# A change to a kernel

A Trainium2 kernel in raw Bass. Each change is traced through the code before it is run; then its result is given, and at the end why.

## The inputs

From the reference program:

~~~python
kernel_name = 'mk_rec_standalone_d1_rec_r8_ef249e'
_drawn_inputs = setup_inputs
def setup_inputs(seed: int=0):
    np.random.seed(seed)
    _w = jnp.asarray
    def _rec_inputs():
        import jax
        import jax.numpy as jnp
        _rk = jax.random.key(seed)
        r_q = -9.80646e-05 + 1.00041 * jax.random.normal(jax.random.fold_in(_rk, 1), (2048, 128), jnp.float32)
        r_k = -9.97791e-05 + 0.999858 * jax.random.normal(jax.random.fold_in(_rk, 2), (2048, 200, 128), jnp.float32)
        r_mask = jax.random.randint(jax.random.fold_in(_rk, 3), (2048, 200), 0, 2, jnp.int32)
        return (r_q, r_k, r_mask)
    r_q, r_k, r_mask = _rec_inputs()
    def _L0_rec_setup():
        import jax, jax.numpy as jnp
        import numpy as np
        B, L, D, H = (512, 200, 128, 64)
        NEG = -1000000000.0
        key = jax.random.key(seed)
        ks = jax.random.split(key, 6)
        q = jax.random.normal(ks[0], (B, D), dtype=jnp.float32)
        k = jax.random.normal(ks[1], (B, L, D), dtype=jnp.float32)
        mask = jax.random.randint(ks[2], (B, L), 0, 2, dtype=jnp.int32)
        W1 = jax.random.normal(ks[3], (4 * D, H), dtype=jnp.float32) * (1.0 / np.sqrt(4 * D))
        b1 = jnp.zeros((H,), dtype=jnp.float32)
        alpha = jnp.full((1,), 0.25, dtype=jnp.float32)
        W2 = jax.random.normal(ks[4], (H, 1), dtype=jnp.float32) * (1.0 / np.sqrt(H))
        b2 = jnp.zeros((1,), dtype=jnp.float32)
        return {'q': q, 'k': k, 'mask': mask, 'W1': W1, 'b1': b1, 'alpha': alpha, 'W2': W2, 'b2': b2}
    _L0_rec_all = _L0_rec_setup()
    _L0_rec_in = {k: v for k, v in _L0_rec_all.items() if k in ('W1', 'b1', 'alpha', 'W2', 'b2')}
    del _L0_rec_all
    return {'r_q': r_q, 'r_k': r_k, 'r_mask': r_mask, 'L0_rec_W1': _L0_rec_in['W1'], 'L0_rec_b1': _L0_rec_in['b1'], 'L0_rec_alpha': _L0_rec_in['alpha'], 'L0_rec_W2': _L0_rec_in['W2'], 'L0_rec_b2': _L0_rec_in['b2']}
def setup_inputs(seed=0):
    import zlib
    import numpy as np
    out = dict(_drawn_inputs(seed))
    spreads = {'L0_rec_b1': (0.0, 0.275)}
    factors = {}
    for name, (base, spread) in spreads.items():
        noise = np.random.default_rng([zlib.crc32(name.encode()), seed]).standard_normal(out[name].shape)
        drawn = base * np.exp(spread * noise) if base else spread * noise
        out[name] = jnp.asarray(drawn.astype(out[name].dtype))
    for name, factor in factors.items():
        out[name] = (out[name] * factor).astype(out[name].dtype)
    return out
~~~

## The kernel

This version passes the check below.

~~~python
from contextlib import ExitStack
import concourse.bass as bass
from concourse import mybir
F32 = mybir.dt.float32
I32 = mybir.dt.int32
ALU = mybir.AluOpType
ACT = mybir.ActivationFunctionType
AX_X = mybir.AxisListType.X
P = 128
B, L, D, H = 2048, 200, 128, 64
SUB = 16
KP = P // SUB
J = L // KP
TILES = B // SUB
GT = 4
GB = GT * SUB
GROUPS = TILES // GT
SLOTS = 8
LAG = 5
PAIRS = SUB // 2
PHASES = 4
BATCH = 4
BATCHES = [(j, min(j + BATCH, J)) for j in range(0, J, BATCH)]
NB = len(BATCHES)
QUADS = 4
QP = P // QUADS
HALF_Q = QP // 2
NEG = -1000000000.0
JV = 10
POOL_CUTS = [JV] + [JV + (J - JV) * q // (PHASES - 1) for q in range(PHASES)]
EVEN, ODD = (NB + 1) // 2, NB // 2
def ge(eng, sem, value):
    if not isinstance(value, int) or value > 0:
        eng.wait_ge(sem, value)
def run_steps(eng, step):
    for s in range(SLOTS):
        step(0, s)
    with eng.Fori(1, TILES // SLOTS - 1) as it:
        for s in range(SLOTS):
            step(it, s)
    for n in range(TILES - SLOTS, TILES + LAG + 1):
        step(n // SLOTS, n % SLOTS)
def tile_at(it, s, back=0):
    at = s - back
    return it * SLOTS + at, at % SLOTS, it * (SLOTS // GT) + at // GT, at % GT
def round_of(it, s, back=0):
    return it + (s - back) // SLOTS
def inside(n, least, end):
    return not isinstance(n, int) or least <= n < end
def attention_pooling(nc, r_q, r_k, r_mask, W1, b1, alpha, W2, b2, out):
    k_tiles = r_k.rearrange("(n b) (i j) d -> n (b i) (j d)", b=SUB, i=KP)
    mask_rows = r_mask.rearrange("(g s c w) l -> g c s w l", s=GT, c=QUADS, w=SUB // QUADS)
    out_rows = out.rearrange("(g s p) d -> g p s d", s=GT, p=SUB)
    probs_dram = nc.dram_tensor("probs_scratch", [2, P, L], F32, kind="Internal").ap()
    probs_tiles = probs_dram.rearrange("x (c h s w) (i j) -> x h s c (w i) j", c=QUADS, h=2, s=GT, i=KP)[:, 0]
    with ExitStack() as ctx:
        def sb(name, shape, dt=F32):
            return ctx.enter_context(nc.sbuf_tensor(name, shape, dt))
        def ps(name, shape):
            return ctx.enter_context(nc.psum_tensor(name, shape, F32))
        def sem(name):
            return ctx.enter_context(nc.semaphore(name))
        keys = sb("keys", [P, SLOTS, J * D])
        keysT = sb("keysT", [P, 2, J * P])
        weff = sb("weff", [P, 2, SUB, H])
        weff_q = sb("weff_q", [P, SUB, H])
        hidden = sb("hidden", [P, 2, PAIRS // 2, L])
        act = sb("act", [P, 2, PAIRS // 2, L])
        masks = sb("masks", [P, 2, L], I32)
        masked = sb("masked", [P, 2, L], I32)
        logits = sb("logits", [P, L])
        expd = sb("expd", [P, L])
        probs = sb("probs", [P, 2, L])
        probs_k = sb("probs_k", [P, 2, GT, J])
        pool_w = sb("pool_w", [P, 2, J - JV, SUB])
        parts = sb("parts", [P, 2, D])
        products = sb("products", [P, JV * D])
        parts_v = sb("parts_v", [P, 2, D])
        pooled = sb("pooled", [SUB, 2, GT * D])
        neg_max = sb("neg_max", [P, 1])
        exp_sum = sb("exp_sum", [P, 1])
        inv_sum = sb("inv_sum", [P, 1])
        ident = sb("ident", [P, P])
        own_b = sb("own_b", [P, SUB])
        quad_b = sb("quad_b", [P, SUB])
        neg = sb("neg", [P, L])
        q_sb = sb("q_sb", [P, B // P, D])
        qT = sb("qT", [P, B])
        w1 = sb("w1", [P, 4, H])
        wq_f = sb("wq_f", [P, H])
        wk_f = sb("wk_f", [P, H])
        wp_f = sb("wp_f", [P, H])
        wsum = sb("wsum", [P, 2, H])
        al = sb("al", [P, 1])
        sgn2 = sb("sgn2", [P, 1])
        sgn = sb("sgn", [P, 1])
        b1c = sb("b1c", [P, 1])
        b1s = sb("b1s", [P, 1])
        b2c = sb("b2c", [P, 1])
        w2c = sb("w2c", [P, 1])
        w2win = sb("w2win", [P, 2 * HALF_Q - 2])
        bias = sb("bias", [P, B // 2])
        trP = [ps(f"trP{x}", [P, BATCH * P]) for x in range(2)]
        hP = [ps(f"hP{x}", [P, 512]) for x in range(2)]
        scoreP = ps("scoreP", [P, 512])
        partP = ps("partP", [P, 512])
        pooledP = ps("pooledP", [P, 512])
        keys_in = [sem(f"keys_in{x}") for x in range(SLOTS)]
        mask_in = [sem(f"mask_in{x}") for x in range(2)]
        params_in = sem("params_in")
        consts_done = sem("consts_done")
        consts_base = sem("consts_base")
        zeroed = sem("zeroed")
        fold = sem("fold")
        qT_trans = sem("qT_trans")
        qT_done = sem("qT_done")
        bias_mm = sem("bias_mm")
        setup_done = sem("setup_done")
        trans_done = sem("trans_done")
        keysT_even = sem("keysT_even")
        keysT_odd = sem("keysT_odd")
        products_done = sem("products_done")
        parts_v_done = sem("parts_v_done")
        weffq_done = sem("weffq_done")
        weff_done = sem("weff_done")
        main_done = sem("main_done")
        hidden_done = sem("hidden_done")
        act_done = sem("act_done")
        score_done = sem("score_done")
        logits_read = sem("logits_read")
        mask_ready = sem("mask_ready")
        logits_masked = sem("logits_masked")
        max_done = sem("max_done")
        exp_done = sem("exp_done")
        inv_done = sem("inv_done")
        probs_done = sem("probs_done")
        probs_out = sem("probs_out")
        probs_in = [sem(f"probs_in{x}") for x in range(2 * GT)]
        poolw_done = sem("poolw_done")
        part_done = sem("part_done")
        parts_done = sem("parts_done")
        pooled_done = sem("pooled_done")
        pooled_moved = sem("pooled_moved")
        out_done = [sem(f"out_done{x}") for x in range(2)]
        PARAMS = 9 * 16
        CONSTS = 4 + QUADS + 2
        block = ctx.enter_context(nc.Block())
        @block.sync
        def _(sp):
            def load_keys(n, s):
                sp.dma_start(keys[:, s, :], k_tiles[n]).then_inc(keys_in[s], 16)
            def load_mask(g, x):
                for c in range(QUADS):
                    sp.dma_start(masks[QP * c:QP * c + HALF_Q, x, :],
                                 mask_rows[g, c]).then_inc(mask_in[x], 16)
            sp.dma_start(w1[:], W1.rearrange("(c p) h -> p c h", p=P)).then_inc(params_in, 16)
            sp.dma_start(al[:], alpha.rearrange("(a b) -> a b", b=1).broadcast_to([P, 1])).then_inc(params_in, 16)
            sp.dma_start(b2c[:], b2.rearrange("(a b) -> a b", b=1).broadcast_to([P, 1])).then_inc(params_in, 16)
            for r in range(2):
                sp.dma_start(b1c[H * r:H * r + H, :], b1.rearrange("(a b) -> a b", b=1)).then_inc(params_in, 16)
                sp.dma_start(w2c[H * r:H * r + H, :], W2).then_inc(params_in, 16)
            q_v = r_q.rearrange("(t p) d -> p t d", p=P)
            load_keys(0, 0)
            for h in range(2):
                sp.dma_start(q_sb[:, 8 * h:8 * h + 8, :], q_v[:, 8 * h:8 * h + 8, :]).then_inc(params_in, 16)
            for n in range(1, SLOTS):
                load_keys(n, n)
                if n == 2:
                    sp.wait_ge(zeroed, 1)
                    load_mask(0, 0)
                    load_mask(1, 1)
            def step(it, s):
                n = tile_at(it, s)[0]
                if s % GT == 2 and inside(n, GT, TILES - GT):
                    g, x = tile_at(it, s)[2] + 1, (s // GT + 1) % 2
                    ge(sp, mask_ready, g - 1)
                    sp.wait_ge(zeroed, 1)
                    load_mask(g, x)
                if inside(n, LAG, TILES - SLOTS + LAG):
                    ge(sp, products_done, n - LAG + 1)
                    ge(sp, part_done, n - LAG + 1)
                    load_keys(n - LAG + SLOTS, (s - LAG) % SLOTS)
                if (s - LAG - 1) % GT == GT - 1 and inside(n, LAG + GT, TILES + LAG + 1):
                    g, x = tile_at(it, s, LAG + 1)[2], (s - LAG - 1) % SLOTS // GT
                    ge(sp, pooled_moved, g + 1)
                    sp.dma_start(out_rows[g], pooled[:, x, :].rearrange("p (s d) -> p s d", s=GT)
                                 ).then_inc(out_done[x], 16)
            run_steps(sp, step)
            for x in range(2):
                sp.wait_ge(out_done[x], 16 * (GROUPS // 2))
        @block.gpsimd
        def _(pool):
            g_ = nc.gpsimd
            g_.memset(ident[:], 0.0).then_inc(consts_base, 1)
            g_.memset(own_b[:], 1.0).then_inc(consts_base, 1)
            g_.memset(quad_b[:], 0.0).then_inc(consts_base, 1)
            g_.memset(neg[:], NEG).then_inc(consts_done, 1)
            pool.wait_ge(consts_base, 3)
            g_.affine_select(out=ident[:], in_=ident[:], compare_op=ALU.not_equal, fill=1.0, base=0,
                             pattern=[[-1, P]], channel_multiplier=1).then_inc(consts_done, 1)
            g_.affine_select(out=own_b[:], in_=own_b[:], compare_op=ALU.is_ge, fill=0.0, base=0,
                             pattern=[[-KP, SUB]], channel_multiplier=1).then_inc(consts_base, 1)
            pool.wait_ge(consts_base, 4)
            g_.affine_select(out=own_b[:], in_=own_b[:], compare_op=ALU.is_ge, fill=0.0, base=KP - 1,
                             pattern=[[KP, SUB]], channel_multiplier=-1).then_inc(consts_done, 1)
            for c in range(QUADS):
                if c:
                    pool.wait_ge(consts_base, 4 + c)
                g_.affine_select(out=quad_b[:], in_=quad_b[:], compare_op=ALU.not_equal, fill=1.0,
                                 base=-QP * c, pattern=[[-1, SUB]], channel_multiplier=1
                                 ).then_inc(consts_base if c < QUADS - 1 else consts_done, 1)
            pool.wait_ge(setup_done, 1)
            def weights(n, x):
                if isinstance(n, int):
                    q_n = qT[:, n * SUB:(n + 1) * SUB]
                else:
                    q_n = qT[:, bass.ds(n * SUB, SUB)]
                ge(pool, weff_done, n)
                g_.tensor_tensor(weff_q[:], q_n.unsqueeze(2).broadcast_to([P, SUB, H]),
                                 wp_f[:].unsqueeze(1).broadcast_to([P, SUB, H]), ALU.mult
                                 ).then_inc(weffq_done, 1)
                ge(pool, weffq_done, n + 1)
                ge(pool, main_done, (n - 1) * PHASES)
                g_.tensor_tensor(weff[:, x, :, :], weff_q[:], wk_f[:].unsqueeze(1).broadcast_to([P, SUB, H]),
                                 ALU.add).then_inc(weff_done, 1)
            weights(0, 0)
            def step(it, s):
                n = tile_at(it, s)[0]
                if inside(n, LAG, TILES + LAG):
                    m, ms, _, sg = tile_at(it, s, LAG)
                    x = ms // GT % 2
                    pool.wait_ge(probs_in[GT * x + sg], (round_of(it, s, LAG) + 1) * 16)
                    ge(pool, part_done, m - 1)
                    g_.tensor_tensor(pool_w[:, ms % 2, :, :],
                                     probs_k[:, x, sg, JV:J].unsqueeze(2).broadcast_to([P, J - JV, SUB]),
                                     own_b[:].unsqueeze(1).broadcast_to([P, J - JV, SUB]), ALU.mult
                                     ).then_inc(poolw_done, 1)
                if inside(n, 0, TILES - 1):
                    weights(n + 1, (s + 1) % 2)
            run_steps(pool, step)
        @block.scalar
        def _(act_e):
            a_ = nc.scalar
            act_e.wait_ge(setup_done, 1)
            def hidden_pairs(n, s, q):
                ge(act_e, main_done, n * PHASES + q + 1)
                for k in range(2):
                    u = 2 * q + k
                    a, v = u // (PAIRS // 2), u % (PAIRS // 2)
                    if v == 0:
                        ge(act_e, act_done, 2 * n + a - 1)
                    if isinstance(n, int):
                        bias_u = bias[:, n * PAIRS + u:n * PAIRS + u + 1]
                    else:
                        bias_u = bias[:, bass.ds(n * PAIRS + u, 1)]
                    a_.activation(hidden[:, a, v, :], hP[q % 2][:, k * L:(k + 1) * L], ACT.Identity,
                                  bias=bias_u).then_inc(hidden_done, 1)
            def move_batch(n, s, b):
                if b == 0:
                    ge(act_e, main_done, (n - 1) * PHASES)
                ge(act_e, trans_done, n * NB + b + 1)
                j0, j1 = BATCHES[b]
                a_.activation(keysT[:, s % 2, j0 * P:j1 * P], trP[(s * NB + b) % 2][:, 0:(j1 - j0) * P],
                              ACT.Copy).then_inc(keysT_even, 1)
            for b in range(0, NB, 2):
                move_batch(0, 0, b)
            def step(it, s):
                n = tile_at(it, s)[0]
                if inside(n, LAG + 1, TILES + LAG + 1):
                    m, ms, _, _ = tile_at(it, s, LAG + 1)
                    ge(act_e, part_done, m + 1)
                    ge(act_e, pooled_done, m - 1)
                    a_.activation(parts[:, ms % 2, :], partP[:, 0:D], ACT.Copy).then_inc(parts_done, 1)
                for q in range(PHASES):
                    if inside(n, 0, TILES - 1):
                        move_batch(n + 1, (s + 1) % SLOTS, 2 * q)
                    scored = s % GT == 0 and inside(n, GT, TILES + 1)
                    g, x = tile_at(it, s, GT)[2], (s // GT + 1) % 2
                    if q == 2 and scored:
                        ge(act_e, poolw_done, (g - 1) * GT)
                        ge(act_e, products_done, (g - 1) * GT)
                        ge(act_e, probs_done, g + 1)
                        act_e.dma_start(probs_dram[x], probs[:, x, :]).then_inc(probs_out, 16)
                    t = q + 1 if s % GT == 1 else 0
                    if (q == 3 and scored) or (t in range(1, GT) and inside(n, GT, TILES + GT)):
                        g, x = tile_at(it, s, GT)[2], (s // GT + 1) % 2
                        if t == 0:
                            ge(act_e, probs_out, (g + 1) * 16)
                        act_e.dma_start(probs_k[:, x, t, :], probs_tiles[x, t]
                                        ).then_inc(probs_in[GT * x + t], 16)
                    if q == 1 and scored:
                        ge(act_e, max_done, g + 1)
                        ge(act_e, probs_done, g)
                        a_.activation(expd[:], logits[:], ACT.Exp, bias=neg_max[:], accum_out=exp_sum[:]
                                      ).then_inc(exp_done, 1)
                    if inside(n, 0, TILES):
                        hidden_pairs(n, s, q)
                    if q == 2 and (s - LAG - 1) % GT == GT - 1 and inside(n, LAG + GT, TILES + LAG + 1):
                        _, ms, g, _ = tile_at(it, s, LAG + 1)
                        x = ms // GT % 2
                        ge(act_e, pooled_done, (g + 1) * GT)
                        ge(act_e, out_done[x], round_of(it, s, LAG + 1) * 16)
                        a_.activation(pooled[:, x, :], pooledP[0:SUB, :], ACT.Copy).then_inc(pooled_moved, 1)
            run_steps(act_e, step)
        @block.vector
        def _(dve):
            v_ = nc.vector
            v_.memset(scoreP[:], 0.0)
            v_.memset(partP[:], 0.0)
            v_.memset(w2win[:], 0.0).then_inc(fold, 1)
            v_.memset(masks[:].rearrange("p a l -> p (a l)"), 0).then_inc(zeroed, 1)
            dve.wait_ge(params_in, PARAMS)
            v_.tensor_scalar(sgn2[:], al[:], 1.0, 2.0, ALU.is_le, ALU.mult).then_inc(fold, 1)
            v_.tensor_tensor(wsum[:, 0, :], w1[:, 0, :], w1[:, 2, :], ALU.add).then_inc(fold, 1)
            v_.tensor_tensor(wsum[:, 1, :], w1[:, 1, :], w1[:, 2, :], ALU.subtract).then_inc(fold, 1)
            dve.wait_ge(fold, 4)
            v_.tensor_scalar(sgn[:], sgn2[:], 1.0, None, ALU.subtract).then_inc(fold, 1)
            dve.wait_ge(fold, 5)
            v_.tensor_scalar(wq_f[:], wsum[:, 0, :], sgn[:], None, ALU.mult)
            v_.tensor_scalar(wk_f[:], wsum[:, 1, :], sgn[:], None, ALU.mult)
            v_.tensor_scalar(wp_f[:], w1[:, 3, :], sgn[:], None, ALU.mult)
            v_.tensor_scalar(b1s[:], b1c[:], sgn[:], None, ALU.mult)
            for r in range(2):
                v_.tensor_scalar(w2win[H * r:H * r + H, HALF_Q - 2 + r:HALF_Q - 1 + r],
                                 w2c[H * r:H * r + H, :], sgn[H * r:H * r + H, :], None, ALU.mult
                                 ).then_inc(fold, 1)
            for t in range(B // P // BATCH):
                dve.wait_ge(qT_trans, t + 1)
                v_.tensor_copy(qT[:, t * BATCH * P:(t + 1) * BATCH * P], trP[t % 2][:]).then_inc(qT_done, 1)
            for c in range(2):
                dve.wait_ge(bias_mm, c + 1)
                v_.tensor_scalar(bias[:, c * 512:(c + 1) * 512], hP[c][:], b1s[:], None, ALU.add
                                 ).then_inc(fold, 1)
            dve.wait_ge(fold, 9)
            dve.wait_ge(consts_done, 4)
            v_.tensor_copy(sgn2[:], sgn[:]).then_inc(setup_done, 1)
            def move_batch(n, s, b):
                if b == 1:
                    ge(dve, main_done, (n - 1) * PHASES)
                ge(dve, trans_done, n * NB + b + 1)
                j0, j1 = BATCHES[b]
                v_.tensor_copy(keysT[:, s % 2, j0 * P:j1 * P], trP[(s * NB + b) % 2][:, 0:(j1 - j0) * P]
                               ).then_inc(keysT_odd, 1)
            def activate(n, s, a):
                ge(dve, hidden_done, (2 * n + a + 1) * (PAIRS // 2))
                ge(dve, score_done, 2 * n + a - 1)
                h_ = hidden[:, a, :, :].rearrange("p v l -> p (v l)")
                v_.scalar_tensor_tensor(act[:, a, :, :].rearrange("p v l -> p (v l)"), h_, al[:], h_,
                                        ALU.mult, ALU.max).then_inc(act_done, 1)
            def mask_scores(g, x):
                ge(dve, score_done, (g + 1) * (2 * GT))
                ge(dve, exp_done, g)
                v_.tensor_scalar(logits[:].rearrange("p (i j) -> p j i", i=KP),
                                 scoreP[:, 0:L].rearrange("p (j i) -> p j i", i=KP), b2c[:], None, ALU.add
                                 ).then_inc(logits_read, 1)
                dve.wait_ge(consts_done, 1)
                ge(dve, logits_read, g + 1)
                ge(dve, mask_ready, g + 1)
                v_.copy_predicated(logits[:], masked[:, x, :], neg[:]).then_inc(logits_masked, 1)
                ge(dve, logits_masked, g + 1)
                v_.tensor_reduce(neg_max[:], logits[:], AX_X, ALU.max, negate=True).then_inc(max_done, 1)
            def normalise(g, x):
                ge(dve, exp_done, g + 1)
                v_.reciprocal(inv_sum[:], exp_sum[:]).then_inc(inv_done, 1)
                ge(dve, inv_done, g + 1)
                ge(dve, probs_out, (g - 1) * 16)
                v_.tensor_scalar(probs[:, x, :], expd[:], inv_sum[:], None, ALU.mult).then_inc(probs_done, 1)
            for b in range(1, NB, 2):
                move_batch(0, 0, b)
            def multiply(it, s):
                m, ms, _, sg = tile_at(it, s, LAG)
                x = ms // GT
                dve.wait_ge(probs_in[GT * x + sg], (round_of(it, s, LAG) + 1) * 16)
                dve.wait_ge(keys_in[ms], (round_of(it, s, LAG) + 1) * 16)
                ge(dve, parts_v_done, m)
                v_.tensor_tensor(products[:].rearrange("p (j d) -> p j d", d=D),
                                 keys[:, ms, 0:JV * D].rearrange("p (j d) -> p j d", d=D),
                                 probs_k[:, x, sg, 0:JV].unsqueeze(2).broadcast_to([P, JV, D]), ALU.mult
                                 ).then_inc(products_done, 1)
            def add_products(m, ms):
                ge(dve, products_done, m + 1)
                ge(dve, pooled_done, m - 1)
                v_.tensor_reduce(parts_v[:, ms % 2, :], products[:].rearrange("p (j d) -> p d j", d=D),
                                 AX_X, ALU.add).then_inc(parts_v_done, 1)
            def step(it, s):
                n = tile_at(it, s)[0]
                scored = s % GT == 0 and inside(n, GT, TILES + 1)
                g, x = tile_at(it, s, GT)[2], (s // GT + 1) % 2
                for q in range(PHASES):
                    if 2 * q + 1 < NB and inside(n, 0, TILES - 1):
                        move_batch(n + 1, (s + 1) % SLOTS, 2 * q + 1)
                    if q == 0 and scored:
                        mask_scores(g, x)
                    if inside(n, LAG, TILES + LAG):
                        if q == (2 if scored else 0):
                            multiply(it, s)
                        if q == 2 and not scored:
                            add_products(*tile_at(it, s, LAG)[:2])
                    if q == 1 and scored:
                        normalise(g, x)
                    if q % 2 and inside(n, 0, TILES):
                        activate(n, s, q // 2)
                    if q == 2 and s % GT == 1 and inside(n, 0, TILES):
                        dve.wait_ge(mask_in[s // GT], (it + 1) * (16 * QUADS))
                        ge(dve, logits_masked, tile_at(it, s)[2] - 1)
                        v_.tensor_scalar(masked[:, s // GT, :], masks[:, s // GT, :], 0, None, ALU.is_equal
                                         ).then_inc(mask_ready, 1)
                    if q == 3 and scored and inside(n, LAG, TILES + LAG):
                        add_products(*tile_at(it, s, LAG)[:2])
            run_steps(dve, step)
        @block.tensor
        def _(pe):
            t_ = nc.tensor
            pe.wait_ge(params_in, PARAMS)
            pe.wait_ge(consts_done, 4)
            for t in range(B // P):
                if t % BATCH == 0 and t >= 2 * BATCH:
                    pe.wait_ge(qT_done, t // BATCH - 1)
                mm = t_.transpose(trP[t // BATCH % 2][:, t % BATCH * P:(t % BATCH + 1) * P], q_sb[:, t, :],
                                  ident[:])
                if t % BATCH == BATCH - 1:
                    mm.then_inc(qT_trans, 1)
            pe.wait_ge(fold, 7)
            pe.wait_ge(qT_done, B // P // BATCH)
            for c in range(2):
                for r in range(2):
                    mm = t_.matmul(hP[c][H * r:H * r + H, :], wq_f[:],
                                   qT[:, 1024 * c:1024 * (c + 1)].rearrange("p (n c a r) -> p r n a c", c=QUADS, a=2, r=2)[:, r],
                                   start=True, stop=True)
                mm.then_inc(bias_mm, 1)
            def transpose_batch(n, s, rnd, b):
                if b == 0:
                    pe.wait_ge(keys_in[s], (rnd + 1) * 16)
                if b == 0:
                    ge(pe, keysT_odd, n * ODD)
                elif b == 1 or b % 2 == 0:
                    ge(pe, keysT_even, n * EVEN + b // 2)
                else:
                    ge(pe, keysT_odd, n * ODD + b // 2)
                j0, j1 = BATCHES[b]
                for j in range(j0, j1):
                    mm = t_.transpose(trP[(s * NB + b) % 2][:, (j - j0) * P:(j - j0 + 1) * P],
                                      keys[:, s, j * D:(j + 1) * D], ident[:])
                mm.then_inc(trans_done, 1)
            def first_layer(n, s, q):
                if q == 0:
                    ge(pe, keysT_even, (n + 1) * EVEN)
                    ge(pe, keysT_odd, (n + 1) * ODD)
                    ge(pe, weff_done, n + 1)
                ge(pe, hidden_done, 2 * (n * PHASES + q - 1))
                kT = keysT[:, s % 2, :].rearrange("p (j c) -> p j c", j=J)
                for k in range(2):
                    for r in range(2):
                        b = 4 * (2 * (q % 2) + k) + 2 * (q // 2) + r
                        mm = t_.matmul(hP[q % 2][H * r:H * r + H, k * L:(k + 1) * L], weff[:, s % 2, b, :],
                                       kT[:, :, b * KP:(b + 1) * KP], start=True, stop=True)
                mm.then_inc(main_done, 1)
            def second_layer(n, s, g, a):
                ge(pe, act_done, 2 * n + a + 1)
                if s % GT == 0 and a == 0:
                    ge(pe, logits_read, g)
                t = 2 * (s % GT) + a
                for c in range(QUADS):
                    mm = t_.matmul(scoreP[QP * c:QP * c + HALF_Q, 0:L],
                                   w2win[:, HALF_Q - 2 - 2 * t:2 * HALF_Q - 2 - 2 * t],
                                   act[:, a, c, :], start=(t == 0), stop=(t == 2 * GT - 1))
                mm.then_inc(score_done, 1)
            def pool_keys(m, ms, q):
                if q == 1:
                    ge(pe, poolw_done, m + 1)
                    ge(pe, parts_done, m)
                for j in range(POOL_CUTS[q], POOL_CUTS[q + 1]):
                    c = (j - JV) % QUADS
                    mm = t_.matmul(partP[QP * c:QP * c + SUB, 0:D], pool_w[:, ms % 2, j - JV, :],
                                   keys[:, ms, j * D:(j + 1) * D], start=(j - JV < QUADS),
                                   stop=(j + QUADS >= J))
                if q == PHASES - 1:
                    mm.then_inc(part_done, 1)
            def add_parts(m, ms, g):
                ge(pe, parts_done, m + 1)
                if ms % GT == 0:
                    ge(pe, pooled_moved, g)
                sums = pooledP[0:SUB, (ms % GT) * D:(ms % GT + 1) * D]
                t_.matmul(sums, quad_b[:], parts[:, ms % 2, :], start=True, stop=False)
                ge(pe, parts_v_done, m + 1)
                t_.matmul(sums, own_b[:], parts_v[:, ms % 2, :], start=False, stop=True
                          ).then_inc(pooled_done, 1)
            pe.wait_ge(setup_done, 1)
            for b in range(NB):
                transpose_batch(0, 0, 0, b)
            def step(it, s):
                n = tile_at(it, s)[0]
                for q in range(PHASES):
                    if inside(n, 0, TILES - 1):
                        for b in range(2 * q, min(2 * q + 2, NB)):
                            transpose_batch(n + 1, (s + 1) % SLOTS, round_of(it, s, -1), b)
                    if q == 1 and inside(n, 1, TILES + 1):
                        second_layer(n - 1, (s - 1) % SLOTS, tile_at(it, s, 1)[2], 1)
                    if q == 3 and inside(n, 0, TILES):
                        second_layer(n, s, tile_at(it, s)[2], 0)
                    if inside(n, 0, TILES):
                        first_layer(n, s, q)
                    if q == 1 and inside(n, LAG + 1, TILES + LAG + 1):
                        add_parts(*tile_at(it, s, LAG + 1)[:3])
                    if q > 0 and inside(n, LAG, TILES + LAG):
                        pool_keys(n - LAG, (s - LAG) % SLOTS, q)
            run_steps(pe, step)
_INS = ["r_q", "r_k", "r_mask", "L0_rec_W1", "L0_rec_b1", "L0_rec_alpha", "L0_rec_W2", "L0_rec_b2"]
def kernel(**inputs):
    import numpy as np
    import concourse.bacc as bacc
    from concourse.bass_utils import run_bass_kernel_spmd
    nc = bacc.Bacc("TRN2", target_bir_lowering=False, num_devices=1)
    arrays, args = {}, []
    for name in _INS:
        a = np.ascontiguousarray(inputs[name])
        arrays[f"in_{name}"] = a
        args.append(nc.dram_tensor(f"in_{name}", a.shape, mybir.dt.from_np(a.dtype), kind="ExternalInput").ap())
    args.append(nc.dram_tensor("out_rows", (B, D), F32, kind="ExternalOutput").ap())
    attention_pooling(nc, *args)
    r = run_bass_kernel_spmd(nc, [arrays], core_ids=[0])
    return r.results[0]["out_rows"]
~~~

## The check

Each version is built for the chip and then run in the instruction-level simulator with its race detector on. The run must end, and the outputs must be finite and agree with the reference within bounds. A version can fail by a data race, a semaphore race, a deadlock, NaN or inf, wrong values, a read of memory that it has not written, or a refusal by the build. The simulator fills memory that was never written with NaN and refuses most reads of bytes that still belong to an earlier tile.

## Change 1, to the kernel above

~~~diff
--- before.py
+++ after.py
@@ -26,9 +26,11 @@
 QP = P // QUADS
 HALF_Q = QP // 2
 NEG = -1000000000.0
-JV = 10
+JV = 13
 POOL_CUTS = [JV] + [JV + (J - JV) * q // (PHASES - 1) for q in range(PHASES)]
-EVEN, ODD = (NB + 1) // 2, NB // 2
+BANK = [0, 1, 2, 0, 1, 2, 1]
+BY_VECTOR = [6]
+BY_SCALAR = [b for b in range(NB) if b not in BY_VECTOR]
 def ge(eng, sem, value):
     if not isinstance(value, int) or value > 0:
         eng.wait_ge(sem, value)
@@ -100,7 +102,7 @@
         w2c = sb("w2c", [P, 1])
         w2win = sb("w2win", [P, 2 * HALF_Q - 2])
         bias = sb("bias", [P, B // 2])
-        trP = [ps(f"trP{x}", [P, BATCH * P]) for x in range(2)]
+        trP = [ps(f"trP{x}", [P, BATCH * P]) for x in range(3)]
         hP = [ps(f"hP{x}", [P, 512]) for x in range(2)]
         scoreP = ps("scoreP", [P, 512])
         partP = ps("partP", [P, 512])
@@ -117,8 +119,8 @@
         bias_mm = sem("bias_mm")
         setup_done = sem("setup_done")
         trans_done = sem("trans_done")
-        keysT_even = sem("keysT_even")
-        keysT_odd = sem("keysT_odd")
+        keysT_scalar = sem("keysT_scalar")
+        keysT_vector = sem("keysT_vector")
         products_done = sem("products_done")
         parts_v_done = sem("parts_v_done")
         weffq_done = sem("weffq_done")
@@ -256,13 +258,13 @@
                     a_.activation(hidden[:, a, v, :], hP[q % 2][:, k * L:(k + 1) * L], ACT.Identity,
                                   bias=bias_u).then_inc(hidden_done, 1)
             def move_batch(n, s, b):
-                if b == 0:
+                if b == BY_SCALAR[0]:
                     ge(act_e, main_done, (n - 1) * PHASES)
                 ge(act_e, trans_done, n * NB + b + 1)
                 j0, j1 = BATCHES[b]
-                a_.activation(keysT[:, s % 2, j0 * P:j1 * P], trP[(s * NB + b) % 2][:, 0:(j1 - j0) * P],
-                              ACT.Copy).then_inc(keysT_even, 1)
-            for b in range(0, NB, 2):
+                a_.activation(keysT[:, s % 2, j0 * P:j1 * P], trP[BANK[b]][:, 0:(j1 - j0) * P],
+                              ACT.Copy).then_inc(keysT_scalar, 1)
+            for b in BY_SCALAR:
                 move_batch(0, 0, b)
             def step(it, s):
                 n = tile_at(it, s)[0]
@@ -273,7 +275,9 @@
                     a_.activation(parts[:, ms % 2, :], partP[:, 0:D], ACT.Copy).then_inc(parts_done, 1)
                 for q in range(PHASES):
                     if inside(n, 0, TILES - 1):
-                        move_batch(n + 1, (s + 1) % SLOTS, 2 * q)
+                        for b in BY_SCALAR:
+                            if b // 2 == q:
+                                move_batch(n + 1, (s + 1) % SLOTS, b)
                     scored = s % GT == 0 and inside(n, GT, TILES + 1)
                     g, x = tile_at(it, s, GT)[2], (s // GT + 1) % 2
                     if q == 2 and scored:
@@ -281,6 +285,13 @@
                         ge(act_e, products_done, (g - 1) * GT)
                         ge(act_e, probs_done, g + 1)
                         act_e.dma_start(probs_dram[x], probs[:, x, :]).then_inc(probs_out, 16)
+                    if q == 1 and scored:
+                        ge(act_e, max_done, g + 1)
+                        ge(act_e, probs_done, g)
+                        a_.activation(expd[:], logits[:], ACT.Exp, bias=neg_max[:], accum_out=exp_sum[:]
+                                      ).then_inc(exp_done, 1)
+                    if inside(n, 0, TILES):
+                        hidden_pairs(n, s, q)
                     t = q + 1 if s % GT == 1 else 0
                     if (q == 3 and scored) or (t in range(1, GT) and inside(n, GT, TILES + GT)):
                         g, x = tile_at(it, s, GT)[2], (s // GT + 1) % 2
@@ -288,13 +299,6 @@
                             ge(act_e, probs_out, (g + 1) * 16)
                         act_e.dma_start(probs_k[:, x, t, :], probs_tiles[x, t]
                                         ).then_inc(probs_in[GT * x + t], 16)
-                    if q == 1 and scored:
-                        ge(act_e, max_done, g + 1)
-                        ge(act_e, probs_done, g)
-                        a_.activation(expd[:], logits[:], ACT.Exp, bias=neg_max[:], accum_out=exp_sum[:]
-                                      ).then_inc(exp_done, 1)
-                    if inside(n, 0, TILES):
-                        hidden_pairs(n, s, q)
                     if q == 2 and (s - LAG - 1) % GT == GT - 1 and inside(n, LAG + GT, TILES + LAG + 1):
                         _, ms, g, _ = tile_at(it, s, LAG + 1)
                         x = ms // GT % 2
@@ -335,12 +339,12 @@
             dve.wait_ge(consts_done, 4)
             v_.tensor_copy(sgn2[:], sgn[:]).then_inc(setup_done, 1)
             def move_batch(n, s, b):
-                if b == 1:
+                if b == BY_VECTOR[0]:
                     ge(dve, main_done, (n - 1) * PHASES)
                 ge(dve, trans_done, n * NB + b + 1)
                 j0, j1 = BATCHES[b]
-                v_.tensor_copy(keysT[:, s % 2, j0 * P:j1 * P], trP[(s * NB + b) % 2][:, 0:(j1 - j0) * P]
-                               ).then_inc(keysT_odd, 1)
+                v_.tensor_copy(keysT[:, s % 2, j0 * P:j1 * P], trP[BANK[b]][:, 0:(j1 - j0) * P]
+                               ).then_inc(keysT_vector, 1)
             def activate(n, s, a):
                 ge(dve, hidden_done, (2 * n + a + 1) * (PAIRS // 2))
                 ge(dve, score_done, 2 * n + a - 1)
@@ -365,7 +369,7 @@
                 ge(dve, inv_done, g + 1)
                 ge(dve, probs_out, (g - 1) * 16)
                 v_.tensor_scalar(probs[:, x, :], expd[:], inv_sum[:], None, ALU.mult).then_inc(probs_done, 1)
-            for b in range(1, NB, 2):
+            for b in BY_VECTOR:
                 move_batch(0, 0, b)
             def multiply(it, s):
                 m, ms, _, sg = tile_at(it, s, LAG)
@@ -387,8 +391,10 @@
                 scored = s % GT == 0 and inside(n, GT, TILES + 1)
                 g, x = tile_at(it, s, GT)[2], (s // GT + 1) % 2
                 for q in range(PHASES):
-                    if 2 * q + 1 < NB and inside(n, 0, TILES - 1):
-                        move_batch(n + 1, (s + 1) % SLOTS, 2 * q + 1)
+                    if inside(n, 0, TILES - 1):
+                        for b in BY_VECTOR:
+                            if b // 2 == q:
+                                move_batch(n + 1, (s + 1) % SLOTS, b)
                     if q == 0 and scored:
                         mask_scores(g, x)
                     if inside(n, LAG, TILES + LAG):
@@ -400,13 +406,13 @@
                         normalise(g, x)
                     if q % 2 and inside(n, 0, TILES):
                         activate(n, s, q // 2)
+                    if q == 3 and scored and inside(n, LAG, TILES + LAG):
+                        add_products(*tile_at(it, s, LAG)[:2])
                     if q == 2 and s % GT == 1 and inside(n, 0, TILES):
                         dve.wait_ge(mask_in[s // GT], (it + 1) * (16 * QUADS))
                         ge(dve, logits_masked, tile_at(it, s)[2] - 1)
                         v_.tensor_scalar(masked[:, s // GT, :], masks[:, s // GT, :], 0, None, ALU.is_equal
                                          ).then_inc(mask_ready, 1)
-                    if q == 3 and scored and inside(n, LAG, TILES + LAG):
-                        add_products(*tile_at(it, s, LAG)[:2])
             run_steps(dve, step)
         @block.tensor
         def _(pe):
@@ -431,21 +437,20 @@
             def transpose_batch(n, s, rnd, b):
                 if b == 0:
                     pe.wait_ge(keys_in[s], (rnd + 1) * 16)
-                if b == 0:
-                    ge(pe, keysT_odd, n * ODD)
-                elif b == 1 or b % 2 == 0:
-                    ge(pe, keysT_even, n * EVEN + b // 2)
-                else:
-                    ge(pe, keysT_odd, n * ODD + b // 2)
+                last = [x for x in range(-NB, b) if BANK[x % NB] == BANK[b]][-1]
+                by = BY_VECTOR if last % NB in BY_VECTOR else BY_SCALAR
+                tile = n if last >= 0 else n - 1
+                ge(pe, keysT_vector if by is BY_VECTOR else keysT_scalar,
+                   tile * len(by) + by.index(last % NB) + 1)
                 j0, j1 = BATCHES[b]
                 for j in range(j0, j1):
-                    mm = t_.transpose(trP[(s * NB + b) % 2][:, (j - j0) * P:(j - j0 + 1) * P],
+                    mm = t_.transpose(trP[BANK[b]][:, (j - j0) * P:(j - j0 + 1) * P],
                                       keys[:, s, j * D:(j + 1) * D], ident[:])
                 mm.then_inc(trans_done, 1)
             def first_layer(n, s, q):
                 if q == 0:
-                    ge(pe, keysT_even, (n + 1) * EVEN)
-                    ge(pe, keysT_odd, (n + 1) * ODD)
+                    ge(pe, keysT_scalar, (n + 1) * len(BY_SCALAR))
+                    ge(pe, keysT_vector, (n + 1) * len(BY_VECTOR))
                     ge(pe, weff_done, n + 1)
                 ge(pe, hidden_done, 2 * (n * PHASES + q - 1))
                 kT = keysT[:, s % 2, :].rearrange("p (j c) -> p j c", j=J)
@@ -494,16 +499,16 @@
                     if inside(n, 0, TILES - 1):
                         for b in range(2 * q, min(2 * q + 2, NB)):
                             transpose_batch(n + 1, (s + 1) % SLOTS, round_of(it, s, -1), b)
-                    if q == 1 and inside(n, 1, TILES + 1):
-                        second_layer(n - 1, (s - 1) % SLOTS, tile_at(it, s, 1)[2], 1)
-                    if q == 3 and inside(n, 0, TILES):
-                        second_layer(n, s, tile_at(it, s)[2], 0)
                     if inside(n, 0, TILES):
                         first_layer(n, s, q)
                     if q == 1 and inside(n, LAG + 1, TILES + LAG + 1):
                         add_parts(*tile_at(it, s, LAG + 1)[:3])
                     if q > 0 and inside(n, LAG, TILES + LAG):
                         pool_keys(n - LAG, (s - LAG) % SLOTS, q)
+                    if q == 0 and inside(n, 1, TILES + 1):
+                        second_layer(n - 1, (s - 1) % SLOTS, tile_at(it, s, 1)[2], 1)
+                    if q == 3 and inside(n, 0, TILES):
+                        second_layer(n, s, tile_at(it, s)[2], 0)
             run_steps(pe, step)
 _INS = ["r_q", "r_k", "r_mask", "L0_rec_W1", "L0_rec_b1", "L0_rec_alpha", "L0_rec_W2", "L0_rec_b2"]
 def kernel(**inputs):
~~~

### Trace

1. Hunks in order.
 - Constants: `JV` goes 10 to 13; `BANK`, `BY_VECTOR`, `BY_SCALAR` replace `EVEN`/`ODD`.
 - `trP` grows from 2 to 3 PSUM tiles.
 - `keysT_even`/`keysT_odd` become `keysT_scalar`/`keysT_vector`.
 - ScalarE moves batches 0-5 and VectorE moves batch 6, both in the prelude and in the steps.
 - ScalarE's `Exp` block and `hidden_pairs` now precede the `probs_k` DMA.
 - VectorE's late `add_products` now precedes the mask block.
 - TensorE's `transpose_batch` waits are recomputed from `BANK`, and `first_layer` waits on the new counts.
 - `second_layer(n-1, ..., 1)` moves from q=1 to q=0, and both `second_layer` calls move to the end of the phase.

2. PSUM space. Each `trP` tile is 512 fp32, which is 2 KiB or one bank. The sum is 3 `trP` + 2 `hP` + `scoreP` + `partP` + `pooledP` = 8 banks. The Trainium skill's PSUM page gives 8 banks per partition, so the fit is exact.

3. SBUF. `products` grows from 5120 to 6656 B and `pool_w` shrinks from 1920 to 1536 B, a net 1152 B. The large tiles are `keys` 102400, `keysT` 25600, `weff` plus `weff_q` 12288, `hidden` plus `act` 12800, `q_sb` plus `qT` 16384; with the rest the total is about 199000 B. The usable figure is about 208 KiB (212992 B), so more than 13 KB is left.

4. `JV = 13`. `POOL_CUTS` = [13, 13, 17, 21, 25]. Phase 1 covers j=13..16, all with `start` since j-13 < 4, one per quadrant. Phase 2 covers 17..20. Phase 3 covers 21..24, all with `stop` since j+4 >= 25. Each quadrant gets three matmuls and one opening. `pool_w` has 12 entries, indexed 0..11. VectorE takes `keys[:, ms, 0:JV * D]`, columns 0..12. The 25 positions are covered once, and `products` is reshaped on the same `JV`.

5. Bank hand-over. NB = 7. Could a transpose overwrite an unread bank? Predecessors evaluated from `last`:
 - b0 (bank 0): last=-4, batch 3 of tile n-1, scalar 6(n-1)+4.
 - b1 (bank 1): last=-1, batch 6, vector (n-1)+1 = n.
 - b2 (bank 2): last=-2, batch 5, scalar 6(n-1)+6.
 - b3: last=0, scalar 6n+1.
 - b4: last=1, scalar 6n+2.
 - b5: last=2, scalar 6n+3.
 - b6: last=4, scalar 6n+5.

 For tile 0 the carried values are -2, 0 and 0, so `ge` emits no wait. For tile 10, b0 waits 58 and b1 waits 10. For tile 127, b1 waits 127. Each count is incremented by one engine in batch order, so it names one particular copy. Bank 1 has mixed readers, but b6 is written only after ScalarE's b4 copy and the next b1 only after VectorE's b6 copy; no two engines are there together.

6. Tile 0 against the setup use of the banks. The q transposes use `trP[t // BATCH % 2]`, banks 0 and 1, and TensorE passes `pe.wait_ge(qT_done, B // P // BATCH)` before any key transpose. Bank 2 is fresh. Batch 6 reads only the 128 columns it wrote.

7. `keysT` reuse. Tile n overwrites the half that tile n-2 used. ScalarE waits `main_done` (n-1)*4 at batch 0; VectorE waits it at batch 6, its first and only one. `first_layer` needs scalar 6(n+1) and vector n+1, which is all seven batches. Both directions are ordered.

8. Prelude. ScalarE does batches 0..5 for tile 0 after `setup_done`; VectorE increments that semaphore before waiting `trans_done` 7. TensorE waits `setup_done`, then b3..b6 need only ScalarE copies. This chain advances.

9. Does the earlier `second_layer(n-1, 1)` wait on something later? At step n, q=0 it needs `act_done` 2n, which is `activate(n-1, 1)` at VectorE step n-1, q=3. That needs `hidden_done` 8n, so ScalarE step n-1, q=3, so `first_layer(n-1, 3)`. Just ahead of it VectorE moves b6 of tile n, needing `trans_done` 7n+7, issued in TensorE step n-1, q=3. All of these lie before TensorE step n. The following `activate(n, 1)` waits `score_done` 2n, which this call supplies, so `act` half 1 stays guarded.

10. A scored step, n=8 (g=1). VectorE `mask_scores` waits `score_done` 16, given by TensorE at step 8, q=0 after `first_layer(8, 0)`. ScalarE's q=1 moves b2 and b3 of tile 9; b3 waits only for scalar 55, ScalarE's own q=0 copy. `Exp` follows `max_done` 2, VectorE `normalise` follows `exp_done` 2, and ScalarE q=2 sends `probs` after `probs_done` 2. TensorE q=1 needs `parts_v_done` 3 (m=2, VectorE step 7) and `poolw_done` 4; Pool reads `probs_in` for sg=3, started at step 5. No cycle. `second_layer(8, 0)` at q=3 waits `logits_read` 2, so `scoreP` is not restarted before it is read.

11. The delayed `probs_k` DMA. For t=0 it now follows `hidden_pairs(8, 3)`, which needs `main_done` 36. That comes from TensorE q=3, ahead of `second_layer(8, 0)`. TensorE's q=1 and q=2 `pool_keys` use tile 3, not the group being fetched. The first consumers of t=0 are VectorE and Pool at step 9, m=4. For t=1..3, step 9 starts them at q=0..2 after `hidden_pairs(9, 0..2)`; their `act_done` waits 17 and 18 belong to VectorE step 8, and the consumers are at steps 10..12. VectorE's step 9 `activate` follows only the t=0 multiply.

12. Does that DMA still have its overwrite guards? `poolw_done` and `products_done` (g-1)*4 are waited at q=2, before the t=0 DMA at q=3, on the same engine; they cover group g-2's readers. `probs_out` is waited in full before t=0, and the later pieces follow it. DMA order is not assumed: each piece has its own `probs_in`.

13. The VectorE swap is inert: late `add_products` is for s%4==0 and the mask block for s%4==1. At trailing step n=128, `second_layer(127, 1)` still runs since `inside(n, 1, TILES + 1)` admits 128, giving `score_done` 256 for the last group. `pool_keys` runs through 132 and `add_parts` through 133, as before. The last `probs_k` pieces go out at 128 and 129, ahead of their readers at 129 to 132.

14. Forecast. No ordering, space or value fault was found. The riskiest new access is bank 1, shared by batches 1, 4 and 6 with two reading engines; it closes with `tile * len(by) + by.index(last % NB) + 1`, which names the exact earlier copy. The reordered ScalarE and TensorE queues wait only on earlier work. The version is expected to pass.

Verdict before the run: it passes the check (chance of passing: 91 in 100).

### Result

The version passed the check.

## Why change 1 passed

A near version failed with a data race:

~~~text
PsumBankConflict: PSUM bank conflict (core 0): Activation READ(trP0) and the earlier PE WRITE(trP0) both use PSUM bank 0, partitions 0-31, and nothing orders them: the earlier instruction is PE instruction #32 and engine Activation is only synchronized with PE instructions through #24.
Prior Instruction I-2836 :  PE Matmult out=[dt.float32@trP0_set+384:[[512, 128], [1, 128]]] in=[dt.float32@ident_set:[[128, 128], [1, 128]], dt.float32@keys_set+1408:[[25600, 128], [1, 128]]] start_tensor_calc=True stop_tensor_calc=True is_transpose=True tile_size=(128, 128) tile_position=(0, 0)  update:S[trans_done]++1
[cut]
~~~

From that version to this one (the hunks that bear on the fault; 7 others are left out):

~~~diff
--- before.py
+++ after.py
@@ -445,5 +445,5 @@
                 j0, j1 = BATCHES[b]
                 for j in range(j0, j1):
-                    mm = t_.transpose(trP[(s * NB + b) % 2][:, (j - j0) * P:(j - j0 + 1) * P],
+                    mm = t_.transpose(trP[BANK[b]][:, (j - j0) * P:(j - j0 + 1) * P],
                                       keys[:, s, j * D:(j + 1) * D], ident[:])
                 mm.then_inc(trans_done, 1)
~~~

The new hand-over of the `trP` banks is where this could most easily break. The wait before each transpose batch is computed from `BANK`, and both copies read `trP[BANK[b]]`. So the wait protects the right bank only if the write uses the same index, as `mm = t_.transpose(trP[BANK[b]][:, ...` does.

The near version kept the write at `trP[(s * NB + b) % 2]`. Its PE #32 writes `trP0_set+384` from `keys_set+1408`. Since 1408 = 11 * 128, this is j = 11, the last transpose of tile 0's batch 2, and (0 * 7 + 2) % 2 = 0 puts it in `trP0`. The wait treated batch 2 as bank 2, whose count for tile 0 is -6 + 6 = 0, so `ge` emits nothing.

ScalarE was synchronized through #24. Counting 16 query transposes, 4 bias matmuls and four per batch, #24 ends batch 0, so the reader is likely batch 0's copy of `trP[BANK[0]]`. The message does not name it.

The message states the rule: two engines used one PSUM bank and partitions with nothing ordering them. The Trainium skill's PSUM page likewise has different engines collide on one bank and quadrant. In the passing version batch 2 goes to `trP2`, and batch 3, the next writer of `trP0`, waits for scalar count 1.

The trace in hindsight. The forecast was right. Step 5 decided it: its seven predecessors and counts recount correctly, including 58 and 10 for tile 10. It took the written bank to be `BANK[b]` without quoting the transpose's output, the very index that the near version had wrong.

One phrase is false. Step 11 says "VectorE's step 9 `activate` follows only the t=0 multiply"; `activate(9, 1)` at q=3 also follows `add_products`, the mask block with its `mask_in` wait, and the batch 6 move. The conclusion stands.

The pass settles the open doubts about cycles from the reordered queues (steps 9 to 11), in the simulator, and the space sums. A run on the chip was not run.

To carry over. When a change gives buffers a new assignment table and derives the waits from it, check that the write, the read and the wait of each batch all use that same table, starting with the first tile, where carried waits drop out.
